# A change to a kernel

A Trainium2 kernel in raw Bass. Each change is traced through the code before it is run; then its result is given, and at the end why.

## The inputs

The reference program's inputs, by name, type and shape:

~~~text
x: float32 [32, 112, 256]
ctx_512: float32 [32, 375, 128]
L0_attn_W_in: float32 [768, 256]
L0_attn_W_out: float32 [256, 256]
L0_attn_W_g1: float32 [128, 256]
L0_attn_W_g2: float32 [256, 128]
L0_attn_ln_w: float32 [256]
L0_xattn_Wq: float32 [256, 256]
L0_xattn_bq: float32 [256]
L0_xattn_Wk: float32 [128, 256]
L0_xattn_bk: float32 [256]
L0_xattn_Wv: float32 [128, 256]
L0_xattn_bv: float32 [256]
L0_xattn_Wo: float32 [256, 256]
L0_xattn_bo: float32 [256]
L0_ffn_W1: float32 [1024, 256]
L0_ffn_b1: float32 [1024]
L0_ffn_W2: float32 [256, 1024]
L0_ffn_b2: float32 [256]
L0_ffn_scale: float32 []
~~~

## The kernel

This version passes the check below. Parts that the changes do not touch are left out, as marked.

~~~python
import numpy as np
import concourse.bass as bass
from concourse import mybir
from contextlib import ExitStack
F32 = mybir.dt.float32
BF16 = mybir.dt.bfloat16
F32R = mybir.dt.float32r
I32 = mybir.dt.int32
ALU = mybir.AluOpType
ACT = mybir.ActivationFunctionType
AX = mybir.AxisListType
B, S, E = 32, 112, 256
D = 128
H = E // D
KE = E // 128
SC, C = 375, 128
NH, DK = 16, 16
HID = 1024
EPS = 1e-5
GELU = "gelu_and_others"
LOG_EXP = "natural_log_exp_and_others"
LEFT = [[(0, 1, 112, 64, 63)], [(0, 2, 64, 32, 31)], [(0, 3, 32, 16, 15)], [(0, 7, 16, 8, 7)]]
RIGHT = [[(64, 1, 112, 48, 63)], [(32, 2, 64, 16, 31), (48, 1, 112, 16, 31)], [(16, 3, 32, 16, 15)], [(8, 7, 16, 8, 7)]]
BASE = 8
BASE_CUT = 3
LEVELS = len(LEFT) + 1
LOG_MAX = 20.0
GATE_MAX = 40.0
SEG = 4
GT = 2 * S
GROUPS = B // 2
def tokens_of(run):
    first, blocks, stride, length, _ = run
    return [first + n * stride + i for n in range(blocks) for i in range(length)]
# ... lines 35 to 59 left out
    own_batch = (batch_of[:, None] == np.arange(FT)[None, :] // S).astype(f)
    own_rows = np.repeat((row[:, None] % LR == np.arange(LR)[None, :]).astype(f)[:, :, None], E // LR, axis=2)
    return {"c_own_batch": own_batch, "c_own_rows": own_rows, "c_sel": sel, "c_vmask": vmask, "c_ident": ident, "c_masks": np.ascontiguousarray(masks), "c_keep": keep.reshape(128, SEG * S)}
def after(eng, sem, value):
    if not isinstance(value, int) or value > 0:
        eng.wait_ge(sem, value)
def apart(eng, m):
    eng.sem_inc(m.passed, 1)
def there(g, n):
    return not isinstance(g, int) or 0 <= g < n
def steps(eng, first, lo, hi, last, step):
    for g in range(first, lo):
        step(g, g // 2, g % 2)
    with eng.Fori(0, (hi - lo) // 2) as i:
        for k in range(2):
            step(i * 2 + (lo + k), i + lo // 2, k)
    for g in range(hi, last):
        step(g, g // 2, g % 2)
def blocks(seg, run):
    first, n, stride, length, _ = run
    a = seg[:, :, first:first + length]
    return bass.AP(tensor=a.tensor, offset=a.offset, ap=[list(a.ap[0]), list(a.ap[1]), [stride, n], list(a.ap[2])])
def cuts(seg, run):
    _, n, stride, length, cut = run
    a = seg[:, :, cut:cut + 1]
    return bass.AP(tensor=a.tensor, offset=a.offset, ap=[list(a.ap[0]), list(a.ap[1]), [stride, n], [0, length]])
class Memory:
    pass
def gla_phase(nc, m, ctx, io):
    def sb(name, shape, dt=F32):
        return ctx.enter_context(nc.sbuf_tensor(name, shape, dt))
    def sem(name):
        return ctx.enter_context(nc.semaphore(name))
    W = SEG * S
# ... lines 94 to 120 left out
    on = sb("on", [S, 2, E])
# ... lines 122 to 137 left out
    N = GROUPS
    def kinds(g):
        return [i for i in range(2) if there(g - 1 - i, N)]
    with nc.Block() as block:
        @block.sync
        def _(sp):
            sp.dma_start(w_in[:, :, :], io["W_inT"].rearrange("(k p) n -> p k n", p=128)).then_inc(s["w_here"], 16)
            sp.dma_start(w_g1[:, :, :], io["W_g1T"].rearrange("(k p) n -> p k n", p=128)).then_inc(s["w_here"], 16)
            sp.dma_start(w_g2[:, :], io["W_g2T"]).then_inc(s["w_here"], 16)
            sp.dma_start(w_out[:, :, :], io["W_outT"].rearrange("(k p) n -> p k n", p=128)).then_inc(s["w_here"], 16)
            sp.dma_start(ln_w[:, :], io["ln_w"]).then_inc(s["w_here"], 16)
            sp.dma_start(masks[:, :, :], io["c_masks"].rearrange("p (l n) -> p l n", l=LEVELS)).then_inc(s["w_here"], 16)
            sp.dma_start(keep[:, :], io["c_keep"]).then_inc(s["w_here"], 16)
            def step(g, half, k):
                if there(g + 2, N):
                    after(sp, s["v_ps"], g + 1)
                    apart(sp, m)
                    sp.dma_start(xT[k][:, :, :], io["xT"][:, :, bass.ds((g + 2) * GT, GT)].rearrange("k p n -> p k n")).then_inc(xT_in[k], 16)
                if there(g, N):
                    after(sp, s["r1_done"], g - 1)
                    apart(sp, m)
                    sp.dma_start(xr[k][:, :, :], io["x"][bass.ds(g * 2, 2), :, :].rearrange("b s e -> s b e")).then_inc(xr_in[k], 16)
            steps(sp, -2, 2, N - 2, N, step)
        WTS = 7 * 16
# ... lines 162 to 396 left out
        def _(pool):
            pool.wait_ge(s["zeroed"], 1)
            def step(g, half, k):
                n, nk = g + 1, 1 - k
                f = g + 2
                if there(f, N):
                    after(pool, s["hats_done"], f)
                    pool.wait_ge(s["f_done"], f + 1)
                    apart(pool, m)
                    pool.tensor_scalar(kk[:, :, :].rearrange("p g s -> p (g s)"), sg[:, 0, :], -1.0, 1.0, ALU.mult, ALU.add).then_inc(s["k_done"], 1)
                if there(g - 2, N):
                    pool.wait_ge(s["x1_done"], g - 1)
                    pool.tensor_tensor(m.xres[:, bass.ds((g - 2) * 2, 2), :], x1[k][:, :, :], m.bo_rows[:, :, :], ALU.add).then_inc(s["x1_kept"], 1)
                if there(f, N):
                    pool.wait_ge(s["dec_done"], f + 1)
                    pool.wait_ge(s["k_done"], f + 1)
                    pool.wait_ge(s["q_done"], f + 1)
                    after(pool, s["a_ps"], (f - 1) * LEVELS)
                    for l in range(LEVELS - 1):
                        for run in LEFT[l]:
                            pool.tensor_tensor(blocks(kh[k][:, l], run), blocks(kk, run), blocks(dec[:, l], run), ALU.mult)
                        for run in RIGHT[l]:
                            pool.tensor_tensor(blocks(qh[k][:, l], run), blocks(qq, run), blocks(dec[:, l], run), ALU.mult)
                    pool.tensor_tensor(qh[k][:, LEVELS - 1], qq[:, :, :], dec[:, LEVELS - 1], ALU.mult)
                    pool.tensor_tensor(kh[k][:, LEVELS - 1], kk[:, :, :], dec[:, LEVELS], ALU.mult).then_inc(s["hats_done"], 1)
            steps(pool, -2, 2, N - 2, N + 2, step)
K_PART = [0, 0, 1, 1, 0, 2]
Q_PART = [0, 1, 0, 1, 2, 0]
TERMS = len(K_PART)
SHIFT_ROW = TERMS * DK
CHUNK = [0, 128, SC - 128]
CHUNKS = len(CHUNK)
UNITS = NH // 4
SLOTS = UNITS * CHUNKS
VW = DK + 1
PIECES = 6
PAIRS = B // 2
def attention_phase(nc, m, ctx, io):
    def sb(name, shape, dt=F32):
        return ctx.enter_context(nc.sbuf_tensor(name, shape, dt))
    def sem(name):
        return ctx.enter_context(nc.semaphore("a_" + name))
    W = 4 * S
# ... lines 440 to 446 left out
    bq = sb("bq", [128, KE])
    bqs = sb("bqs", [128, KE])
# ... lines 449 to 457 left out
    KS = [sb(f"KS{k}", [SHIFT_ROW + 1, NH, 2 * SC], BF16) for k in range(2)]
    QS = [sb(f"QS{k}", [SHIFT_ROW + 1, NH, GT], BF16) for k in range(2)]
    V = [sb(f"V{k}", [128, 2, CHUNKS, NH, VW]) for k in range(2)]
    RING = 4
    EARLY = 2
    LAG = 2
    PT = [sb(f"PT{k}", [128, W]) for k in range(RING)]
    nm = sb("nm", [S, NH], BF16)
    mT = sb("mT", [NH, S], BF16)
    aT = sb("aT", [128, W])
    lz = sb("lz", [128, W])
    rz = sb("rz", [128, W])
# ... lines 470 to 475 left out
    rstd = sb("rstd_a", [S, 1])
    kscr = nc.dram_tensor("k_parts", (PAIRS, 3, KE, 128, 2 * SC), BF16, kind="Internal").ap()
    qscr = nc.dram_tensor("q_parts", (PAIRS, 3, KE, 128, GT), BF16, kind="Internal").ap()
    names = ("w_here ready bq_scaled ctxK_in ctxV_in k_ps q_ps v_ps k_sb q_sb v_sb k_rest k2 k3 q_rest q2 q3 "
             "kscr_in qscr_in stack_in max_ps max_done mT_ps mT_sb st_ps pt_done pv_ps aT_done zb_ps lz_done rz_done "
             "aN_done wo_ps r2_done st_done mv_done lnv_done rstd_done x2_done x2T_ps x2T_sb x2_kept").split()
    s = {n: sem(n) for n in names}
# ... lines 483 to 485 left out
    N = PAIRS
    NW = 8 * 16
    def pieces(p, j):
        if j == 0:
            todo = [("k", p + 2, (t, b), t * 2 + b) for t in range(KE) for b in range(2)] + [("q", p + 2, t, t) for t in range(KE)]
        else:
            todo = [("v", p + 1, (b, c), b * CHUNKS + c) for b in range(2) for c in range(CHUNKS)]
        return {2 * i: x + ((i % 2),) for i, x in enumerate(todo)}
    COUNT = {"k": 4, "q": 2, "v": 6}
    def maxima(b, j, slot, k):
        if slot < NH // 2 - EARLY:
            return (b + 1, 1 - j, k if j == 0 else 1 - k, 2 * (slot + EARLY))
        if slot >= SLOTS - EARLY:
            return (b + 2, j, 1 - k, 2 * (slot - SLOTS + EARLY))
        return (B, None, None, None)
    with nc.Block() as block:
        @block.sync
        def _(sp):
            for dst, src in ((wk[:, :], io["Wk"]), (wv[:, :], io["Wv"]), (wq[:, :, :], io["Wq"].rearrange("(k p) n -> p k n", p=128)),
                             (wo[:, :, :], io["Wo_units"]), (sel[:, :], io["c_sel"]), (vmask[:, :], io["c_vmask"]),
                             (bk[:, :], io["bk"]), (bq[:, :], io["bq"])):
                sp.dma_start(dst, src).then_inc(s["w_here"], 16)
            def step(p, half, k):
                nk = 1 - k
                def keep_tokens(b, j):
                    if there(b, B):
                        sp.wait_ge(s["x2_done"], b + 1)
                        for part in range(2):
                            first = 1 + 2 * LR * part
                            apart(sp, m)
                            sp.dma_start(m.lt[part, bass.ds(b, 1)].rearrange("a t e -> t (a e)"), x2[j][first:first + 2 * LR:2, :]).then_inc(lt_out[j], 16)
                if there(p + 1, N):
                    after(sp, s["v_ps"], (p + 1) * 6)
                    apart(sp, m)
                    sp.dma_start(ctxV[:, :], io["ctxT"][:, bass.ds((p + 1) * 2 * SC, 2 * SC)]).then_inc(s["ctxV_in"], 16)
                    after(sp, s["st_ps"], p * 2 * SLOTS)
                    apart(sp, m)
                    sp.wait_ge(s["kscr_in"], (p + 2) * 32)
                    apart(sp, m)
                    sp.wait_ge(s["qscr_in"], (p + 2) * 16)
                    for t in range(TERMS):
                        rows = slice(t * DK, (t + 1) * DK)
                        apart(sp, m)
                        sp.dma_start(KS[nk][rows, :, :], kscr[bass.ds(p + 1, 1), K_PART[t]].rearrange("a t (h d) n -> d (a t h) n", d=DK)).then_inc(s["stack_in"], 16)
                        apart(sp, m)
                        sp.dma_start(QS[nk][rows, :, :], qscr[bass.ds(p + 1, 1), Q_PART[t]].rearrange("a t (h d) n -> d (a t h) n", d=DK)).then_inc(s["stack_in"], 16)
                keep_tokens(p * 2 - 1, 1)
                if there(p + 2, N):
                    for t in range(KE):
                        sp.wait_ge(s["k3"], (p + 2) * 2 + t + 1)
                        apart(sp, m)
                        sp.dma_start(kscr[bass.ds(p + 2, 1), :, t].rearrange("a c p n -> p (a c) n"), kp[:, :, t, :]).then_inc(s["kscr_in"], 16)
                    sp.wait_ge(s["q3"], p + 3)
                    apart(sp, m)
                    sp.dma_start(qscr[bass.ds(p + 2, 1)].rearrange("a c t p n -> p (a c t) n"), qp[:, :, :, :].rearrange("p c t n -> p (c t) n")).then_inc(s["qscr_in"], 16)
                keep_tokens(p * 2, 0)
            steps(sp, -2, 2, N - 2, N + 1, step)
            for k in range(2):
                sp.wait_ge(lt_out[k], (B // 2) * 32)
        @block.tensor
        def _(pe):
# ... lines 547 to 574 left out
            def step(p, half, k):
                nk = 1 - k
                for j in range(2):
                    b = p * 2 + j
                    work = pieces(p, j)
                    for slot in range(SLOTS):
                        if there(b, B):
                            n = b * SLOTS + slot
                            if slot == 0:
                                pe.wait_ge(mrow_in[j], (p + 1) * 16)
                            after(pe, s["pt_done"], n - 1)
                            u, c = slot // CHUNKS, slot % CHUNKS
                            for i in range(4):
                                at = j * SC + CHUNK[c]
# ... lines 589 to 640 left out
            steps(pe, -2, 2, N - 2, N + 1, step)
        @block.vector
        def _(dve):
            dve.wait_ge(s["w_here"], NW)
            dve.memset(pv_bank[:, :], 0.0)
            dve.tensor_copy(idb[:, :], m.ident[:, :])
            for k in range(2):
                dve.memset(KS[k][SHIFT_ROW:SHIFT_ROW + 1, :, :], 1.0)
                for j in range(2):
                    for c in range(CHUNKS):
                        dve.tensor_copy(V[k][:, j, c, :, DK:DK + 1], vmask[:, c:c + 1].to_broadcast([128, NH, 1]))
            dve.tensor_scalar(bqs[:, :], bq[:, :], DK ** -0.5, None, ALU.mult).then_inc(s["ready"], 1)
            def step(p, half, k):
                for j in range(2):
                    b = p * 2 + j
                    for slot in range(SLOTS):
                        a, _, _, first = maxima(b, j, slot, k)
                        if there(a, B):
                            for h in (first, first + 1):
                                dve.wait_ge(s["max_ps"], a * NH + h + 1)
                                if h == 0:
                                    after(dve, s["mT_ps"], a)
                                dve.tensor_reduce(nm[:, h:h + 1], mx_bank[h % 2][0:S, 0:SC], AX.X, ALU.max, negate=True).then_inc(s["max_done"], 1)
                        if there(p + 2, N):
                            q = p + 2
                            for t in range(KE):
                                if j == 0 and slot == (7, 11)[t]:
                                    dve.wait_ge(s["k_rest"], q * 2 + t + 1)
                                    dve.tensor_copy(kp[:, 1, t, :], kr[:, t, :]).then_inc(s["k2"], 1)
                            if j == 1 and slot == 4:
                                dve.wait_ge(s["q_rest"], q + 1)
                                dve.tensor_copy(qp[:, 1], qr[:, :, :]).then_inc(s["q2"], 1)
                        if there(b - 1, B):
                            if slot == 5:
                                dve.wait_ge(s["rz_done"], b)
                                after(dve, s["wo_ps"], b - 1)
                                dve.tensor_tensor(aN[:, :], aT[:, :], rz[:, :], ALU.mult).then_inc(s["aN_done"], 1)
                            if slot == 7:
                                dve.wait_ge(s["wo_ps"], b)
                                dve.tensor_tensor(r2[:, :], misc[0:S, 0:E], m.xres[:, bass.ds(b - 1, 1), :].rearrange("p a e -> p (a e)"), ALU.add).then_inc(s["r2_done"], 1)
                                dve.wait_ge(s["r2_done"], b)
                                dve.bn_stats(st[:, :], r2[:, :]).then_inc(s["st_done"], 1)
                                dve.wait_ge(s["st_done"], b)
                                apart(dve, m)
                                dve.bn_aggr(mv[:, :], st[:, :]).then_inc(s["mv_done"], 1)
                            if slot == 10:
                                dve.wait_ge(s["rstd_done"], b)
                                after(dve, s["x2T_ps"], b - 2)
                                after(dve, s["x2_kept"], b - 2)
                                if there(b - 3, B):
                                    dve.wait_ge(lt_out[1 - j], ((b - 1) // 2 if isinstance(b, int) else p + j - 1) * 32)
                                dve.tensor_scalar(x2[1 - j][:, :], r2[:, :], mv[:, 0:1], rstd[:, 0:1], ALU.subtract, ALU.mult).then_inc(s["x2_done"], 1)
            steps(dve, -2, 2, N - 2, N + 1, step)
# ... lines 694 to 762 left out
        def _(pool):
            def step(p, half, k):
                if there(p + 2, N):
                    q = p + 2
                    for t in range(KE):
                        pool.wait_ge(s["k_sb"], q * 4 + 2 * t + 2)
                        pool.tensor_tensor(kr[:, t, :], kf[:, t, :], kp[:, 0, t, :], ALU.subtract).then_inc(s["k_rest"], 1)
                        pool.wait_ge(s["k2"], q * 2 + t + 1)
                        pool.tensor_tensor(kp[:, 2, t, :], kr[:, t, :], kp[:, 1, t, :], ALU.subtract).then_inc(s["k3"], 1)
                    pool.wait_ge(s["q_sb"], q * 2 + 2)
                    pool.tensor_tensor(qr[:, :, :], qf[:, :, :], qp[:, 0], ALU.subtract).then_inc(s["q_rest"], 1)
                    pool.wait_ge(s["q2"], q + 1)
                    pool.tensor_tensor(qp[:, 2], qr[:, :, :], qp[:, 1], ALU.subtract).then_inc(s["q3"], 1)
                for j in range(2):
                    b = p * 2 + j - 1
                    if there(b, B):
                        pool.wait_ge(s["x2_done"], b + 1)
                        pool.tensor_tensor(m.xres[:, bass.ds(b, 1), :].rearrange("p a e -> p (a e)"), x2[1 - j][:, :], m.b2_rows[:, :], ALU.add).then_inc(s["x2_kept"], 1)
            steps(pool, -2, 2, N - 2, N + 1, step)
FB = 4
FT = FB * S
FGROUPS = B // FB
LR = 4
TILES = HID // 128
def ffn_phase(nc, m, ctx, io):
    def sb(name, shape, dt=F32):
        return ctx.enter_context(nc.sbuf_tensor(name, shape, dt))
    def sem(name):
        return ctx.enter_context(nc.semaphore("f_" + name))
    R = FB * LR
    WCOLS = KE * HID
    assert WCOLS == TILES * E
    w_raw = sb("w_raw", [128, WCOLS])
    w1 = [sb(f"w1{i}", [128, KE, HID], F32R) for i in range(2)]
    w2 = [sb(f"w2{i}", [128, TILES, E], F32R) for i in range(2)]
    x = [sb(f"xp{i}", [128, KE, FT], F32R) for i in range(2)]
    odd1 = [sb(f"odd1{i}", [128, KE, 3, 32], F32R) for i in range(2)]
    odd2 = [sb(f"odd2{i}", [128, KE, 224], F32R) for i in range(2)]
    b1 = sb("b1", [128, TILES])
    scale = sb("scale", [128, 1])
    own_batch = sb("own_batch", [128, FT])
    own_rows = sb("own_rows", [128, LR, E // LR])
    even1 = sb("even1", [96, LR, E])
# ... lines 806 to 808 left out
    even2 = sb("even2", [128, E])
    spread = sb("spread", [128, LR, E // LR])
    spread2 = [sb(f"spread2{i}", [128, LR, E // LR], F32R) for i in range(2)]
    tm = sb("tm", [128, FT])
    tmp = [sb(f"tmp{i}", [128, FT], F32R) for i in range(2)]
    HRING = 4
    h = sb("h", [128, HRING, FT])
    hT = [sb(f"hT{i}", [128, TILES, FT], F32R) for i in range(2)]
    r3 = sb("r3", [S, FB, E])
    x3 = sb("x3", [S, FB, E])
    st = sb("st_f", [S, FB, 6])
    mv = sb("mv_f", [S, FB, 2])
    lnv = sb("lnv_f", [S, FB])
    rstd = sb("rstd_f", [S, FB])
    names = ("w_here w2_here cleared zeroed w1h_done w2h_done w1_low w2_low even1_in even2_in xh_done x_low evens_high evens_done "
             "odd1_done odd2_done c_ps cm_done cs_high cs_done h_ps gelu_done hh_done h_low t_ps tm_done tmh_done tm_low "
             "spread_done spread_high spread_low y_ps r3_done st_done mv_done lnv_done rstd_done x3_done out_done").split()
    s = {n: sem(n) for n in names}
    h_bank = [m.bank[0], m.bank[1], m.bank[6], m.bank[7]]
    c_bank, t_bank, y_bank = m.bank[2], m.bank[3], m.bank[4:6]
    N = FGROUPS
    NW = 5 * 16
    def steps1(eng, step):
        for g in range(-1, 2):
            step(g)
        with eng.Fori(2, N - 1) as g:
            step(g)
        for g in range(N - 1, N + 1):
            step(g)
    def high(eng, out, a):
        return eng.tensor_copy(out, a)
    with nc.Block() as block:
        @block.sync
        def _(sp):
            for dst, src in ((w_raw[:, :].rearrange("p (k n) -> p k n", k=KE), io["W1T"].rearrange("(k p) n -> p k n", p=128)),
                             (b1[:, :], io["b1"]), (scale[:, :], io["scale"]), (own_batch[:, :], io["c_own_batch"]),
                             (own_rows[:, :, :], io["c_own_rows"])):
                sp.dma_start(dst, src).then_inc(s["w_here"], 16)
            sp.wait_ge(s["zeroed"], 1)
            sp.wait_ge(s["w1_low"], 1)
            sp.dma_start(w_raw[:, :].rearrange("p (k n) -> p k n", k=TILES), io["W2T"].rearrange("(k p) n -> p k n", p=128)).then_inc(s["w2_here"], 16)
            def step(g):
                if there(g + 1, N):
                    n = g + 1
                    after(sp, s["evens_done"], n)
                    for q in range(3):
                        for i in range(LR):
                            apart(sp, m)
                            sp.dma_start(even1[32 * q + i:32 * q + R:LR, i, :], m.lt[0, bass.ds(n * FB, FB), i, :]).then_inc(s["even1_in"], 16)
                    after(sp, s["spread_done"], n)
                    for r in range(LR):
                        apart(sp, m)
                        sp.dma_start(even2[32 * r:32 * r + R, :], m.lt[1, bass.ds(n * FB, FB), :, :].rearrange("b i e -> (b i) e")).then_inc(s["even2_in"], 16)
                if there(g - 1, N):
                    sp.wait_ge(s["x3_done"], g)
                    apart(sp, m)
                    sp.dma_start(io["out"][bass.ds((g - 1) * FB, FB), :, :].rearrange("b s e -> s b e"), x3[:, :, :]).then_inc(s["out_done"], 16)
            steps1(sp, step)
            sp.wait_ge(s["out_done"], N * 16)
        @block.tensor
        def _(pe):
            pe.wait_ge(s["w1_low"], 1)
            pe.wait_ge(s["zeroed"], 1)
            def product(out, a, b, start, stop):
                for i, (x, y) in enumerate(((0, 0), (1, 0), (0, 1))):
                    mm = pe.matmul(out, a[x], b[y], start=start and i == 0, stop=stop and i == 2)
                return mm
            def outputs(g, y):
                for b in range(2):
                    out = y_bank[y][0:S, b * E:(b + 1) * E]
                    tok = slice((y * 2 + b) * S, (y * 2 + b + 1) * S)
                    for t in range(TILES):
                        product(out, [a[:, t, tok] for a in hT], [a[:, t, :] for a in w2], t == 0, False)
                    if y == 0 and b == 0:
                        pe.wait_ge(s["tm_low"], g + 1)
                        pe.wait_ge(s["spread_low"], g + 1)
                    mm = product(out, [a[:, tok] for a in tmp], [a[:, :, :].rearrange("p i n -> p (i n)") for a in spread2], False, True)
                mm.then_inc(s["y_ps"], 1)
            def step(g):
                if there(g, N):
                    for t in range(TILES):
                        after(pe, s["gelu_done"], g * TILES + t + 1 - len(h_bank))
                        out = h_bank[t % len(h_bank)][:, 0:FT]
                        for e in range(KE):
                            cols = slice(t * 128, (t + 1) * 128)
                            product(out, [a[:, e, cols] for a in w1], [a[:, e, :] for a in x], e == 0, False)
                        if t == 0:
                            pe.wait_ge(s["cs_done"], g + 1)
                            pe.wait_ge(s["evens_done"], g + 1)
                        pe.matmul(out, evens[:, t // 2, (t % 2) * 128:(t % 2 + 1) * 128], cs[:, :], start=False, stop=True).then_inc(s["h_ps"], 1)
                    pe.wait_ge(s["odd2_done"], g + 1)
                    after(pe, s["tm_done"], g)
                    for r in range(LR):
                        for e in range(KE):
                            pe.wait_ge(s["h_low"], g * TILES + 2 * r + e + 1)
                            mm = product(t_bank[:, 0:FT], [a[:, e, 96 - 32 * r:224 - 32 * r] for a in odd2], [a[:, 2 * r + e, :] for a in hT],
                                         r == 0 and e == 0, r == LR - 1 and e == KE - 1)
                    mm.then_inc(s["t_ps"], 1)
                    if isinstance(g, int) and g == 0:
                        pe.wait_ge(s["w2_low"], 1)
                    after(pe, s["r3_done"], 2 * g)
                    outputs(g, 0)
                if there(g + 1, N):
                    pe.wait_ge(s["odd1_done"], g + 2)
                    for e in range(KE):
                        mm = product(c_bank[0:96, 0:FT], [a[:, e, :, :].rearrange("p q n -> p (q n)") for a in odd1], [a[:, e, :] for a in x], e == 0, e == KE - 1)
                    mm.then_inc(s["c_ps"], 1)
                if there(g, N):
                    outputs(g, 1)
            steps1(pe, step)
        @block.vector
        def _(dve):
            dve.memset(even1[:, :, :], 0.0)
            dve.memset(even2[:, :], 0.0).then_inc(s["cleared"], 1)
            dve.wait_ge(s["cleared"], 1)
            for i in range(2):
                dve.tensor_copy(odd1[i][:, :, :, :].rearrange("p e q n -> p (e q n)"), even2[:, 0:KE * 96])
                for e in range(KE):
                    cp = dve.tensor_copy(odd2[i][:, e, :], even2[:, 0:224])
            cp.then_inc(s["zeroed"], 1)
            dve.wait_ge(s["w_here"], NW)
            raw = w_raw[:, :].rearrange("p (k n) -> p k n", k=KE)
            high(dve, w1[0][:, :, :], raw).then_inc(s["w1h_done"], 1)
            dve.wait_ge(s["w1h_done"], 1)
            dve.tensor_tensor(w1[1][:, :, :], raw, w1[0][:, :, :], ALU.subtract).then_inc(s["w1_low"], 1)
            def step(g):
                if there(g - 1, N):
                    after(dve, s["x3_done"], g - 1)
# ... lines 937 to 949 left out
                if there(g, N):
# ... lines 951 to 958 left out
                    high(dve, spread2[0][:, :, :], spread[:, :, :]).then_inc(s["spread_high"], 1)
                    dve.wait_ge(s["spread_high"], g + 1)
                    dve.tensor_tensor(spread2[1][:, :, :], spread[:, :, :], spread2[0][:, :, :], ALU.subtract).then_inc(s["spread_low"], 1)
                    for t in range(TILES):
                        dve.wait_ge(s["gelu_done"], g * TILES + t + 1)
                        high(dve, hT[0][:, t, :], h[:, t % HRING, :]).then_inc(s["hh_done"], 1)
                if there(g + 1, N):
                    after(dve, s["h_ps"], (g + 1) * TILES)
                    after(dve, s["odd2_done"], g + 1)
                    high(dve, x[0][:, :, :], m.x1T[:, :, bass.ds((g + 1) * FT, FT)]).then_inc(s["xh_done"], 1)
                if isinstance(g, int) and g == -1:
                    dve.wait_ge(s["w2_here"], 16)
                    high(dve, w2[0][:, :, :], w_raw[:, :].rearrange("p (k n) -> p k n", k=TILES)).then_inc(s["w2h_done"], 1)
                if there(g, N):
                    dve.wait_ge(s["t_ps"], g + 1)
                    dve.scalar_tensor_tensor(tm[:, :], t_bank[:, 0:FT], scale[:, 0:1], own_batch[:, :], ALU.mult, ALU.mult).then_inc(s["tm_done"], 1)
                    dve.wait_ge(s["tm_done"], g + 1)
                    high(dve, tmp[0][:, :], tm[:, :]).then_inc(s["tmh_done"], 1)
                    dve.wait_ge(s["tmh_done"], g + 1)
                    dve.tensor_tensor(tmp[1][:, :], tm[:, :], tmp[0][:, :], ALU.subtract).then_inc(s["tm_low"], 1)
                if there(g + 1, N):
                    dve.wait_ge(s["even1_in"], (g + 2) * LR * 3 * 16)
                    high(dve, evens[:, :, :], even1[:, :, :]).then_inc(s["evens_high"], 1)
                    dve.wait_ge(s["evens_high"], g + 2)
                    dve.tensor_tensor(evens[32:64, :, :], even1[32:64, :, :], evens[32:64, :, :], ALU.subtract).then_inc(s["evens_done"], 1)
# ... lines 984 to 986 left out
                    high(dve, cs[:, :], cm[:, :]).then_inc(s["cs_high"], 1)
                    dve.wait_ge(s["cs_high"], g + 2)
                    dve.tensor_tensor(cs[64:96, :], cm[64:96, :], cs[64:96, :], ALU.subtract).then_inc(s["cs_done"], 1)
                if there(g - 1, N):
                    dve.wait_ge(s["rstd_done"], g)
                    after(dve, s["out_done"], (g - 1) * 16)
                    for b in range(FB):
                        ts = dve.tensor_scalar(x3[:, b, :], r3[:, b, :], mv[:, b, 0:1], rstd[:, b:b + 1], ALU.subtract, ALU.mult)
                    ts.then_inc(s["x3_done"], 1)
            steps1(dve, step)
        @block.scalar
        def _(act):
            act.wait_ge(s["w_here"], NW)
            def odd(first, part, e):
                return x[part][:, e, :].rearrange("p (b s) -> p b s", b=FB)[:, :, first:first + 2 * LR:2]
            def step(g):
                if there(g, N):
                    act.preload_act_table_set(GELU)
                    for t in range(TILES):
                        act.wait_ge(s["h_ps"], g * TILES + t + 1)
                        after(act, s["h_low"], g * TILES + t + 1 - HRING)
                        act.activation(h[:, t % HRING, :], h_bank[t % len(h_bank)][:, 0:FT], ACT.Gelu, bias=b1[:, t:t + 1]).then_inc(s["gelu_done"], 1)
                        if t == 0:
                            for part in range(2):
                                for e in range(KE):
                                    cp = act.activation(odd2[part][:, e, 96:96 + R].rearrange("p (b i) -> p b i", b=FB), odd(10, part, e), ACT.Copy)
                            cp.then_inc(s["odd2_done"], 1)
                if there(g + 1, N):
                    act.wait_ge(s["x_low"], g + 2)
                    after(act, s["c_ps"], g + 1)
                    for part in range(2):
                        for e in range(KE):
                            a = odd(2, part, e)
                            src = bass.AP(tensor=a.tensor, offset=a.offset, ap=[list(a.ap[0]), [0, 3], list(a.ap[1]), list(a.ap[2])])
                            cp = act.activation(odd1[part][:, e, :, 0:R].rearrange("p q (b i) -> p q b i", b=FB), src, ACT.Copy)
                    cp.then_inc(s["odd1_done"], 1)
                if there(g - 1, N):
                    act.preload_act_table_set(LOG_EXP)
                    act.wait_ge(s["mv_done"], g)
                    act.activation(lnv[:, :], mv[:, :, 1], ACT.Ln, bias=m.eps[0:S, :]).then_inc(s["lnv_done"], 1)
                    act.wait_ge(s["lnv_done"], g)
                    after(act, s["x3_done"], g - 1)
                    act.activation(rstd[:, :], lnv[:, :], ACT.Exp, scale=-0.5).then_inc(s["rstd_done"], 1)
            steps1(act, step)
        @block.gpsimd
        def _(pool):
            def step(g):
                if there(g, N):
                    for t in range(TILES):
                        pool.wait_ge(s["hh_done"], g * TILES + t + 1)
                        pool.tensor_tensor(hT[1][:, t, :], h[:, t % HRING, :], hT[0][:, t, :], ALU.subtract).then_inc(s["h_low"], 1)
                if there(g + 1, N):
                    pool.wait_ge(s["xh_done"], g + 2)
                    pool.tensor_tensor(x[1][:, :, :], m.x1T[:, :, bass.ds((g + 1) * FT, FT)], x[0][:, :, :], ALU.subtract).then_inc(s["x_low"], 1)
                if isinstance(g, int) and g == -1:
                    pool.wait_ge(s["w2h_done"], 1)
                    pool.tensor_tensor(w2[1][:, :, :], w_raw[:, :].rearrange("p (k n) -> p k n", k=TILES), w2[0][:, :, :], ALU.subtract).then_inc(s["w2_low"], 1)
            steps1(pool, step)
def setup_phase(nc, m, ctx, io):
    def sb(name, shape, dt=F32):
        return ctx.enter_context(nc.sbuf_tensor(name, shape, dt))
    with ExitStack() as own:
        here = own.enter_context(nc.semaphore("s_here"))
        filled = own.enter_context(nc.semaphore("s_filled"))
        spread = own.enter_context(nc.semaphore("s_spread"))
        rows_ps = own.enter_context(nc.semaphore("s_rows_ps"))
        kept = own.enter_context(nc.semaphore("s_kept"))
        m.passed = ctx.enter_context(nc.semaphore("passed"))
        wo = own.enter_context(nc.sbuf_tensor("s_wo", [128, KE, E], F32))
        bv = own.enter_context(nc.sbuf_tensor("s_bv", [128, KE], F32))
        bvs = own.enter_context(nc.sbuf_tensor("s_bvs", [128, KE, S], F32))
        row = own.enter_context(nc.sbuf_tensor("s_row", [1, 2 * E], F32))
        ones = own.enter_context(nc.sbuf_tensor("s_ones", [128, S], F32))
        with nc.Block() as block:
            @block.sync
            def _(sp):
                sp.dma_start(m.ident[:, :], io["c_ident"]).then_inc(here, 16)
                sp.dma_start(wo[:, :, :], io["Wo"].rearrange("(k p) n -> p k n", p=128)).then_inc(here, 16)
                sp.dma_start(bv[:, :], io["bv"]).then_inc(here, 16)
                sp.dma_start(row[0:1, 0:E], io["bo"].rearrange("(a n) -> a n", a=1)).then_inc(here, 16)
                sp.dma_start(row[0:1, E:2 * E], io["b2"].rearrange("(a n) -> a n", a=1)).then_inc(here, 16)
            @block.vector
            def _(dve):
                dve.memset(m.eps[:, :], EPS)
                dve.memset(m.one[:, :], 1.0)
                dve.memset(ones[:, :], 1.0).then_inc(filled, 1)
                dve.wait_ge(filled, 1)
                dve.wait_ge(here, 5 * 16)
                for e in range(KE):
                    ts = dve.tensor_scalar(bvs[:, e, :], ones[:, :], bv[:, e:e + 1], None, ALU.mult)
                ts.then_inc(spread, 1)
                dve.wait_ge(rows_ps, 1)
                for b in range(2):
                    cp = dve.tensor_copy(m.bo_rows[:, b, :], m.bank[0][0:S, 0:E])
                cp.then_inc(kept, 1)
                dve.tensor_copy(m.b2_rows[:, :], m.bank[1][0:S, 0:E]).then_inc(kept, 1)
                dve.wait_ge(kept, 2)
            @block.tensor
            def _(pe):
                pe.wait_ge(spread, 1)
                for e in range(KE):
                    pe.matmul(m.bank[0][0:S, 0:E], bvs[:, e, :], wo[:, e, :], start=(e == 0), stop=False)
                pe.matmul(m.bank[0][0:S, 0:E], ones[0:1, :], row[0:1, 0:E], start=False, stop=True)
                pe.matmul(m.bank[1][0:S, 0:E], ones[0:1, :], row[0:1, E:2 * E], start=True, stop=True).then_inc(rows_ps, 1)
def program(nc, io):
    with ExitStack() as ctx:
        m = Memory()
        m.bank = [ctx.enter_context(nc.psum_tensor(f"bank{i}", [128, 512], F32)) for i in range(8)]
        m.ident = ctx.enter_context(nc.sbuf_tensor("ident", [128, 128], F32))
        m.eps = ctx.enter_context(nc.sbuf_tensor("eps", [128, 1], F32))
        m.one = ctx.enter_context(nc.sbuf_tensor("one", [128, 1], F32))
        m.bo_rows = ctx.enter_context(nc.sbuf_tensor("bo_rows", [S, 2, E], F32))
        m.b2_rows = ctx.enter_context(nc.sbuf_tensor("b2_rows", [S, E], F32))
        m.xres = ctx.enter_context(nc.sbuf_tensor("xres", [S, B, E], F32))
        m.lt = nc.dram_tensor("lora_tokens", (2, B, LR, E), F32, kind="Internal").ap()
        m.x1T = ctx.enter_context(nc.sbuf_tensor("x1T", [128, KE, B * S], F32))
# ... lines 1103 to 1128 left out
def kernel(**inputs):
# ... lines 1130 to 1133 left out
    io = {k: nc.dram_tensor("in_" + k, v.shape, mybir.dt.from_np(v.dtype), kind="ExternalInput").ap() for k, v in arrays.items()}
    io["out"] = nc.dram_tensor("out", (B, S, E), F32, kind="ExternalOutput").ap()
# ... lines 1136 to 1139 left out
~~~

## The check

Each version is built for the chip and then run in the instruction-level simulator with its race detector on. The run must end, and the outputs must be finite and agree with the reference within bounds. A version can fail by a data race, a semaphore race, a deadlock, NaN or inf, wrong values, a read of memory that it has not written, or a refusal by the build. The simulator fills memory that was never written with NaN and refuses most reads of bytes that still belong to an earlier tile.

## Change 1, to the kernel above

~~~diff
--- before.py
+++ after.py
@@ -642,18 +642,22 @@
         @block.vector
         def _(dve):
             dve.wait_ge(s["w_here"], NW)
+            dve.tensor_scalar(bqs[:, :], bq[:, :], DK ** -0.5, None, ALU.mult).then_inc(s["ready"], 1)
             dve.memset(pv_bank[:, :], 0.0)
             dve.tensor_copy(idb[:, :], m.ident[:, :])
-            for k in range(2):
+            def ones(k):
                 dve.memset(KS[k][SHIFT_ROW:SHIFT_ROW + 1, :, :], 1.0)
                 for j in range(2):
                     for c in range(CHUNKS):
                         dve.tensor_copy(V[k][:, j, c, :, DK:DK + 1], vmask[:, c:c + 1].to_broadcast([128, NH, 1]))
-            dve.tensor_scalar(bqs[:, :], bq[:, :], DK ** -0.5, None, ALU.mult).then_inc(s["ready"], 1)
             def step(p, half, k):
                 for j in range(2):
                     b = p * 2 + j
                     for slot in range(SLOTS):
+                        if isinstance(p, int) and p == -1 and j == 1 and slot == SLOTS - EARLY - 1:
+                            ones(0)
+                        if isinstance(p, int) and p == 0 and j == 0 and slot == SLOTS - EARLY - 1:
+                            ones(1)
                         a, _, _, first = maxima(b, j, slot, k)
                         if there(a, B):
                             for h in (first, first + 1):
@@ -797,7 +801,7 @@
     w2 = [sb(f"w2{i}", [128, TILES, E], F32R) for i in range(2)]
     x = [sb(f"xp{i}", [128, KE, FT], F32R) for i in range(2)]
     odd1 = [sb(f"odd1{i}", [128, KE, 3, 32], F32R) for i in range(2)]
-    odd2 = [sb(f"odd2{i}", [128, KE, 224], F32R) for i in range(2)]
+    odd2 = sb("odd2", [128, KE, FB, LR])
     b1 = sb("b1", [128, TILES])
     scale = sb("scale", [128, 1])
     own_batch = sb("own_batch", [128, FT])
@@ -811,8 +815,7 @@
     spread2 = [sb(f"spread2{i}", [128, LR, E // LR], F32R) for i in range(2)]
     tm = sb("tm", [128, FT])
     tmp = [sb(f"tmp{i}", [128, FT], F32R) for i in range(2)]
-    HRING = 4
-    h = sb("h", [128, HRING, FT])
+    h = sb("h", [128, TILES, FT])
     hT = [sb(f"hT{i}", [128, TILES, FT], F32R) for i in range(2)]
     r3 = sb("r3", [S, FB, E])
     x3 = sb("x3", [S, FB, E])
@@ -844,9 +847,7 @@
                              (b1[:, :], io["b1"]), (scale[:, :], io["scale"]), (own_batch[:, :], io["c_own_batch"]),
                              (own_rows[:, :, :], io["c_own_rows"])):
                 sp.dma_start(dst, src).then_inc(s["w_here"], 16)
-            sp.wait_ge(s["zeroed"], 1)
-            sp.wait_ge(s["w1_low"], 1)
-            sp.dma_start(w_raw[:, :].rearrange("p (k n) -> p k n", k=TILES), io["W2T"].rearrange("(k p) n -> p k n", p=128)).then_inc(s["w2_here"], 16)
+            sp.wait_ge(s["cleared"], 1)
             def step(g):
                 if there(g + 1, N):
                     n = g + 1
@@ -859,6 +860,9 @@
                     for r in range(LR):
                         apart(sp, m)
                         sp.dma_start(even2[32 * r:32 * r + R, :], m.lt[1, bass.ds(n * FB, FB), :, :].rearrange("b i e -> (b i) e")).then_inc(s["even2_in"], 16)
+                if isinstance(g, int) and g == -1:
+                    sp.wait_ge(s["w1_low"], 1)
+                    sp.dma_start(w_raw[:, :].rearrange("p (k n) -> p k n", k=TILES), io["W2T"].rearrange("(k p) n -> p k n", p=128)).then_inc(s["w2_here"], 16)
                 if there(g - 1, N):
                     sp.wait_ge(s["x3_done"], g)
                     apart(sp, m)
@@ -867,8 +871,6 @@
             sp.wait_ge(s["out_done"], N * 16)
         @block.tensor
         def _(pe):
-            pe.wait_ge(s["w1_low"], 1)
-            pe.wait_ge(s["zeroed"], 1)
             def product(out, a, b, start, stop):
                 for i, (x, y) in enumerate(((0, 0), (1, 0), (0, 1))):
                     mm = pe.matmul(out, a[x], b[y], start=start and i == 0, stop=stop and i == 2)
@@ -878,6 +880,8 @@
                     out = y_bank[y][0:S, b * E:(b + 1) * E]
                     tok = slice((y * 2 + b) * S, (y * 2 + b + 1) * S)
                     for t in range(TILES):
+                        if y == 0 and b == 0:
+                            pe.wait_ge(s["h_low"], g * TILES + t + 1)
                         product(out, [a[:, t, tok] for a in hT], [a[:, t, :] for a in w2], t == 0, False)
                     if y == 0 and b == 0:
                         pe.wait_ge(s["tm_low"], g + 1)
@@ -886,6 +890,8 @@
                 mm.then_inc(s["y_ps"], 1)
             def step(g):
                 if there(g, N):
+                    if isinstance(g, int) and g == 0:
+                        pe.wait_ge(s["w1_low"], 1)
                     for t in range(TILES):
                         after(pe, s["gelu_done"], g * TILES + t + 1 - len(h_bank))
                         out = h_bank[t % len(h_bank)][:, 0:FT]
@@ -898,11 +904,11 @@
                         pe.matmul(out, evens[:, t // 2, (t % 2) * 128:(t % 2 + 1) * 128], cs[:, :], start=False, stop=True).then_inc(s["h_ps"], 1)
                     pe.wait_ge(s["odd2_done"], g + 1)
                     after(pe, s["tm_done"], g)
-                    for r in range(LR):
-                        for e in range(KE):
-                            pe.wait_ge(s["h_low"], g * TILES + 2 * r + e + 1)
-                            mm = product(t_bank[:, 0:FT], [a[:, e, 96 - 32 * r:224 - 32 * r] for a in odd2], [a[:, 2 * r + e, :] for a in hT],
-                                         r == 0 and e == 0, r == LR - 1 and e == KE - 1)
+                    pe.wait_ge(s["gelu_done"], (g + 1) * TILES)
+                    for e in range(KE):
+                        for r in range(LR):
+                            mm = pe.matmul(t_bank[32 * r:32 * r + R, 0:FT], odd2[:, e, :, :].rearrange("p b i -> p (b i)"), h[:, 2 * r + e, :],
+                                           start=(e == 0), stop=(e == KE - 1), skip_group_check=True)
                     mm.then_inc(s["t_ps"], 1)
                     if isinstance(g, int) and g == 0:
                         pe.wait_ge(s["w2_low"], 1)
@@ -918,19 +924,11 @@
             steps1(pe, step)
         @block.vector
         def _(dve):
-            dve.memset(even1[:, :, :], 0.0)
-            dve.memset(even2[:, :], 0.0).then_inc(s["cleared"], 1)
+            dve.memset(t_bank[:, :], 0.0)
             dve.wait_ge(s["cleared"], 1)
             for i in range(2):
-                dve.tensor_copy(odd1[i][:, :, :, :].rearrange("p e q n -> p (e q n)"), even2[:, 0:KE * 96])
-                for e in range(KE):
-                    cp = dve.tensor_copy(odd2[i][:, e, :], even2[:, 0:224])
+                cp = dve.tensor_copy(odd1[i][:, :, :, :].rearrange("p e q n -> p (e q n)"), even2[:, 0:KE * 96])
             cp.then_inc(s["zeroed"], 1)
-            dve.wait_ge(s["w_here"], NW)
-            raw = w_raw[:, :].rearrange("p (k n) -> p k n", k=KE)
-            high(dve, w1[0][:, :, :], raw).then_inc(s["w1h_done"], 1)
-            dve.wait_ge(s["w1h_done"], 1)
-            dve.tensor_tensor(w1[1][:, :, :], raw, w1[0][:, :, :], ALU.subtract).then_inc(s["w1_low"], 1)
             def step(g):
                 if there(g - 1, N):
                     after(dve, s["x3_done"], g - 1)
@@ -959,16 +957,16 @@
                     high(dve, spread2[0][:, :, :], spread[:, :, :]).then_inc(s["spread_high"], 1)
                     dve.wait_ge(s["spread_high"], g + 1)
                     dve.tensor_tensor(spread2[1][:, :, :], spread[:, :, :], spread2[0][:, :, :], ALU.subtract).then_inc(s["spread_low"], 1)
+                    if isinstance(g, int) and g == 0:
+                        dve.wait_ge(s["w2_here"], 16)
+                        high(dve, w2[0][:, :, :], w_raw[:, :].rearrange("p (k n) -> p k n", k=TILES)).then_inc(s["w2h_done"], 1)
                     for t in range(TILES):
                         dve.wait_ge(s["gelu_done"], g * TILES + t + 1)
-                        high(dve, hT[0][:, t, :], h[:, t % HRING, :]).then_inc(s["hh_done"], 1)
+                        high(dve, hT[0][:, t, :], h[:, t, :]).then_inc(s["hh_done"], 1)
                 if there(g + 1, N):
                     after(dve, s["h_ps"], (g + 1) * TILES)
                     after(dve, s["odd2_done"], g + 1)
                     high(dve, x[0][:, :, :], m.x1T[:, :, bass.ds((g + 1) * FT, FT)]).then_inc(s["xh_done"], 1)
-                if isinstance(g, int) and g == -1:
-                    dve.wait_ge(s["w2_here"], 16)
-                    high(dve, w2[0][:, :, :], w_raw[:, :].rearrange("p (k n) -> p k n", k=TILES)).then_inc(s["w2h_done"], 1)
                 if there(g, N):
                     dve.wait_ge(s["t_ps"], g + 1)
                     dve.scalar_tensor_tensor(tm[:, :], t_bank[:, 0:FT], scale[:, 0:1], own_batch[:, :], ALU.mult, ALU.mult).then_inc(s["tm_done"], 1)
@@ -987,6 +985,12 @@
                     high(dve, cs[:, :], cm[:, :]).then_inc(s["cs_high"], 1)
                     dve.wait_ge(s["cs_high"], g + 2)
                     dve.tensor_tensor(cs[64:96, :], cm[64:96, :], cs[64:96, :], ALU.subtract).then_inc(s["cs_done"], 1)
+                if isinstance(g, int) and g == -1:
+                    dve.wait_ge(s["w_here"], NW)
+                    raw = w_raw[:, :].rearrange("p (k n) -> p k n", k=KE)
+                    high(dve, w1[0][:, :, :], raw).then_inc(s["w1h_done"], 1)
+                    dve.wait_ge(s["w1h_done"], 1)
+                    dve.tensor_tensor(w1[1][:, :, :], raw, w1[0][:, :, :], ALU.subtract).then_inc(s["w1_low"], 1)
                 if there(g - 1, N):
                     dve.wait_ge(s["rstd_done"], g)
                     after(dve, s["out_done"], (g - 1) * 16)
@@ -996,27 +1000,30 @@
             steps1(dve, step)
         @block.scalar
         def _(act):
-            act.wait_ge(s["w_here"], NW)
-            def odd(first, part, e):
-                return x[part][:, e, :].rearrange("p (b s) -> p b s", b=FB)[:, :, first:first + 2 * LR:2]
+            act.wait_ge(s["zeroed"], 1)
+            def odd(part, e):
+                return x[part][:, e, :].rearrange("p (b s) -> p b s", b=FB)[:, :, 2:2 + 2 * LR:2]
             def step(g):
                 if there(g, N):
+                    if isinstance(g, int) and g == 0:
+                        act.wait_ge(s["w_here"], NW)
                     act.preload_act_table_set(GELU)
                     for t in range(TILES):
                         act.wait_ge(s["h_ps"], g * TILES + t + 1)
-                        after(act, s["h_low"], g * TILES + t + 1 - HRING)
-                        act.activation(h[:, t % HRING, :], h_bank[t % len(h_bank)][:, 0:FT], ACT.Gelu, bias=b1[:, t:t + 1]).then_inc(s["gelu_done"], 1)
+                        after(act, s["h_low"], (g - 1) * TILES + t + 1)
+                        act.activation(h[:, t, :], h_bank[t % len(h_bank)][:, 0:FT], ACT.Gelu, bias=b1[:, t:t + 1]).then_inc(s["gelu_done"], 1)
                         if t == 0:
-                            for part in range(2):
-                                for e in range(KE):
-                                    cp = act.activation(odd2[part][:, e, 96:96 + R].rearrange("p (b i) -> p b i", b=FB), odd(10, part, e), ACT.Copy)
+                            after(act, s["t_ps"], g)
+                            for e in range(KE):
+                                tok = m.x1T[:, e, bass.ds(g * FT, FT)].rearrange("p (b s) -> p b s", b=FB)
+                                cp = act.activation(odd2[:, e], tok[:, :, 10:10 + 2 * LR:2], ACT.Copy)
                             cp.then_inc(s["odd2_done"], 1)
                 if there(g + 1, N):
                     act.wait_ge(s["x_low"], g + 2)
                     after(act, s["c_ps"], g + 1)
                     for part in range(2):
                         for e in range(KE):
-                            a = odd(2, part, e)
+                            a = odd(part, e)
                             src = bass.AP(tensor=a.tensor, offset=a.offset, ap=[list(a.ap[0]), [0, 3], list(a.ap[1]), list(a.ap[2])])
                             cp = act.activation(odd1[part][:, e, :, 0:R].rearrange("p q (b i) -> p q b i", b=FB), src, ACT.Copy)
                     cp.then_inc(s["odd1_done"], 1)
@@ -1030,11 +1037,13 @@
             steps1(act, step)
         @block.gpsimd
         def _(pool):
+            pool.memset(even1[:, :, :], 0.0)
+            pool.memset(even2[:, :], 0.0).then_inc(s["cleared"], 1)
             def step(g):
                 if there(g, N):
                     for t in range(TILES):
                         pool.wait_ge(s["hh_done"], g * TILES + t + 1)
-                        pool.tensor_tensor(hT[1][:, t, :], h[:, t % HRING, :], hT[0][:, t, :], ALU.subtract).then_inc(s["h_low"], 1)
+                        pool.tensor_tensor(hT[1][:, t, :], h[:, t, :], hT[0][:, t, :], ALU.subtract).then_inc(s["h_low"], 1)
                 if there(g + 1, N):
                     pool.wait_ge(s["xh_done"], g + 2)
                     pool.tensor_tensor(x[1][:, :, :], m.x1T[:, :, bass.ds((g + 1) * FT, FT)], x[0][:, :, :], ALU.subtract).then_inc(s["x_low"], 1)
~~~

### Trace

1. The diff, in order.
- Attention, vector: the `bqs` tensor_scalar with `ready` moves ahead of the `pv_bank` memset and the `idb` copy. The ones fills of `KS[k]` row 96 and of the last column of `V[k]` move into `step`, at p=-1, j=1, slot 9 and p=0, j=0, slot 9.
- FFN buffers: `odd2` becomes one plain F32 [128, 2, 4, 4] tensor; `h` grows from 4 to 8 slots.
- Sync: the pre-loop waits on `zeroed` and `w1_low` become one wait on `cleared`; the W2 load moves into step -1, after the even loads.
- Tensor: the initial waits on `w1_low` and `zeroed` go. `w1_low` returns at g=0, `h_low` is waited in `outputs`, and the t product becomes eight F32 matmuls into four partition strips of `t_bank`.
- Vector: the `even1`/`even2` memsets leave, a `t_bank` memset arrives, the w1 split moves to the end of step -1, the w2 split to g=0.
- Scalar: first wait is `zeroed`; `w_here` moves to g=0; `odd2` is copied from `m.x1T`.
- Pool: clears `even1`, `even2` and increments `cleared`.

2. `ready` now covers only `bqs`. Can a reader of `idb` or `pv_bank` start too soon? `idb` presumably serves the `nm` transpose, which follows `max_done`, issued later on the vector queue; a pv product comes later still. The tensor waits are left out, so no fault is shown here.

3. `ones(0)` at p=-1, j=1, slot 9. Scores of b=0 first use KS[0] row 96 at p=0. The maxima of a=0 end at b=-1, slot 5 (first = 2*(5+2) = 14), so `mrow_in` alone does not order the fill. At slots 10 and 11 of b=-1 the vector reduces a=1, heads 0 to 3, giving `max_done` 17 to 20 after `ones(0)`. With two `mx_bank` banks, the tensor engine would need 17 before refilling for head 2, ahead of b=0. That wait lies in the omitted part, so the ordering is plausible and unproved. `ones(1)` at p=0, slot 9 precedes p=1 by more than a batch of maxima. The SP stack loads write rows 0 to 95 only, so they do not meet row 96.

4. New `t_bank` product. R = 16; output strips are partitions 0-15, 32-47, 64-79, 96-111, 448 columns, 1792 bytes, inside one bank. Each strip is its own quadrant. The Trainium skill's PSUM page states that a first matmul clears bits over the bank times the quadrants written, so the four e=0 starts do not clear one another, and e=1 adds. Both operands are F32. The rows between strips keep the memset zero, and `tm` reads all 128 rows as zero there. Is the memset ahead of the matmul? The vector queue runs memset, copies, `zeroed`; scalar waits on `zeroed`, then `odd1_done`; tensor waits on `odd1_done` in step -1. That chain closes it.

5. `h` reuse. Scalar at g waits `h_low` >= (g-1)*8+t+1: g=0 gives at most 0, no wait; g=1, t=0 gives 1; g=7, t=7 gives 56. The tensor read of `h` in the t product precedes the next group's `h_ps` on the same queue, and the next gelu waits on that `h_ps`. `odd2` rewrite waits `t_ps` >= g. These hold. `hT[1]` is guarded by the new `h_low` wait at each t when y=0, b=0; later uses follow it.

6. Could the moved weight splits deadlock? Step -1: pool makes `x_low` after `xh_done`, then waits `w2h_done`. Scalar makes `odd1_done`, tensor `c_ps`; vector finishes `cs`, splits w1, increments `w1_low`. SP has issued the even loads, waits `w1_low`, loads W2 into `w_raw` after both readers have finished. Vector at g=0 waits `w2_here` and splits, which frees pool for `w2_low` and then `h_low`. Tensor waits `w1_low`, then `gelu_done` 8, then `w2_low`. Nothing needed before the w2 split comes from pool after its `w2h_done` wait, in the printed lines. No cycle appears.

7. Removed SP wait on `zeroed`. What did it guard? The vector still runs `dve.tensor_copy(odd1[i]..., even2[:, 0:KE * 96])` for i = 0, 1, which reads `even2` columns 0 to 191 on all 128 partitions. It does so after `dve.wait_ge(s["cleared"], 1)`. SP now also waits only `sp.wait_ge(s["cleared"], 1)`. Both are released by the same pool increment.

8. Follow SP at g=-1, n=0. `after(sp, s["evens_done"], n)` with 0 emits no wait. Twelve `even1` loads are issued, each preceded by `apart`, which is `eng.sem_inc(m.passed, 1)`: an increment, not a wait. `after(sp, s["spread_done"], n)` with 0 again emits none. Then four loads write `even2[32 * r:32 * r + R, :]`, columns 0 to 255, rows 0-15, 32-47, 64-79, 96-111. The W2 block's `w1_low` wait comes after these four.

9. Does anything else order the copies before those loads? SP waits on nothing from the vector between `cleared` and the `even2` loads. In the other direction the vector waits for no `even2_in` before the copies. So a DMA write and a vector read of `even2` share bytes with no edge. Before, SP's `zeroed` wait stood on the copy's completion and closed exactly this. If the load lands first, `odd1` would also take token values where zeros are expected; the unordered pair comes first.

10. Is it only a matter of timing? The twelve earlier loads make the copies likely to finish sooner, but issue delay is no order. A race detector that tracks waits should report it on every schedule.

11. Remaining places. `even1`: pool clears it, SP loads after `cleared`, and `evens` is read after `even1_in`. Pool's two memsets touch different tensors and the later one carries the increment. The scalar `b1` read has `w_here` at g=0; `eps` dates from setup. Net space growth is 7168 bytes for `h` less 2*2*224*4 - 128 = 3456 for `odd2`, about 3.6 KiB; the total cannot be formed from what is printed.

12. Weighing. The certain fault is the `even2` pair: vector copies reading against SP loads writing, both released by `cleared`. The attention ordering in step 3 is only an unseen possibility. The forecast is a data race at the start of the FFN phase, while the values may well come out right.

Verdict before the run: it fails with a data race (chance of passing: 6 in 100).

### Result

The version failed with a data race.

~~~text
RaceCondition: Single-core race (core 0)
WRITE(even2) without proper synchronization with prior op READ(even2) which is DVE instruction #1301, but this WRITE is only synchronized with DVE instructions through #1298. The current op is SDMA packets on HWDGE queue of SP (qSPDynamicHW) engines 0,1,2,3,4,5,6,7,8,9,10,11,12,13,14,15 (#389 on engine 0).
Prior Instruction I-8613 : DVE TensorCopy out=[dt.float32r@odd11_set:[[192, 128], [1, 192]]] in=[dt.float32@even2_set:[[256, 128], [1, 192]]]  update:S[f_zeroed]++1
Current Instruction I-7596 :  SP DMACopy out=[dt.float32@even2_set:[[256, 16], [1, 256]]] in=[dt.float32@lora_tokens_set+32768:[[256, 16], [1, 256]]] queue=qSPDynamicHW mode=Copy oob_is_err=True cce_op=AluOpType.bypass single_packet=False ant_dge_precooked=True  update:S[f_even2_in]+=16
~~~

## Trying a fix

Steps 7 to 9 found it: WRITE(even2) is the SP load I-7596; DVE #1301 is the odd11 copy I-8613, incrementing `zeroed`, while the write is ordered only through #1298. The repair must restore that edge; ahead of the `even2` loads it leaves the `even1` loads released by `cleared`.

~~~diff
--- before.py
+++ after.py
@@ -858,4 +858,6 @@
                             sp.dma_start(even1[32 * q + i:32 * q + R:LR, i, :], m.lt[0, bass.ds(n * FB, FB), i, :]).then_inc(s["even1_in"], 16)
                     after(sp, s["spread_done"], n)
+                    if isinstance(g, int) and g == -1:
+                        sp.wait_ge(s["zeroed"], 1)
                     for r in range(LR):
                         apart(sp, m)
~~~

The second copy carries `zeroed` and follows the first on the vector queue, so every `even2` load now comes after both reads. The vector needs only pool's `cleared` to get there, so no cycle arises, and no count or space changes. The `even1` loads need only pool's memset. A later race in the new F32 product, the moved splits or omitted lines could still show, but the printed chains close, so a pass is likely. Chance of passing: 85 in 100.

The patched version failed with a data race.

~~~text
RaceCondition: Single-core race (core 0)
READ(own_batch) without proper synchronization with prior op WRITE(own_batch) that updates f_w_here to 64, but this READ only waited on f_w_here >= 0. The prior op is SDMA packets on HWDGE queue of SP (qSPDynamicHW) engines 0,1,2,3,4,5,6,7,8,9,10,11,12,13,14,15 (#375 on engine 0).
Prior Instruction I-7568 :  SP DMACopy out=[dt.float32@own_batch_set:[[448, 128], [1, 448]]] in=[dt.float32@in_c_own_batch_set:[[448, 128], [1, 448]]] queue=qSPDynamicHW mode=Copy oob_is_err=True cce_op=AluOpType.bypass single_packet=False ant_dge_precooked=True  update:S[f_w_here]+=16
[cut]
~~~

### A second try, on top of the first

The `even2` race is gone; it hid another fault. READ(own_batch) has waited on `f_w_here` only to 0, while I-7568, the fourth of the five SP loads, raises it to 64. The message is cut before the reader. Printed scalar, tensor and pool code has no `own_batch` read, so the reader is likely the vector's `cm` computation in the left-out lines 984 to 986, ahead of the `cs` copy. The change deleted the vector's `w_here` wait before its loop and put it in step -1 after the `cs` block, where the w1 split begins; `cm` already runs earlier in that step. The repair must wait for all five loads, NW = 80, before that read. Placing the wait right after `evens_done` orders every later vector reader and leaves the split at its new position.

~~~diff
--- before.py
+++ after.py
@@ -982,4 +982,6 @@
                     dve.wait_ge(s["evens_high"], g + 2)
                     dve.tensor_tensor(evens[32:64, :, :], even1[32:64, :, :], evens[32:64, :, :], ALU.subtract).then_inc(s["evens_done"], 1)
+                    if isinstance(g, int) and g == -1:
+                        dve.wait_ge(s["w_here"], NW)
                     dve.wait_ge(s["c_ps"], g + 2)
                     dve.scalar_tensor_tensor(cm[:, :], c_bank[0:96, 0:FT], scale[0:96, 0:1], own_batch[0:96, :], ALU.mult, ALU.mult).then_inc(s["cm_done"], 1)
@@ -989,5 +991,4 @@
                     dve.tensor_tensor(cs[64:96, :], cm[64:96, :], cs[64:96, :], ALU.subtract).then_inc(s["cs_done"], 1)
                 if isinstance(g, int) and g == -1:
-                    dve.wait_ge(s["w_here"], NW)
                     raw = w_raw[:, :].rearrange("p (k n) -> p k n", k=KE)
                     high(dve, w1[0][:, :, :], raw).then_inc(s["w1h_done"], 1)
~~~

The wait for 80 now precedes the likely `cm` read, and the same queue carries it forward to the w1 split and the later `scale` and `own_rows` reads. SP issues the five loads before waiting on anything in this phase, so the earlier wait cannot form a cycle; the count is unchanged. The chief risk is a reader elsewhere in the omitted lines, or a numerical or ordering fault later in the rewritten F32 product. Both seem smaller than the chance of a pass. Chance of passing: 87 in 100.

The patched version passed the check.

The patched version passed; it was not run on a chip. The patch cures the fault. The message is cut before the reader, but the context of the second patch prints the line that computes `cm`. It reads `own_batch[0:96, :]`, and of the vector's printed reads of `own_batch` it alone runs in step -1. Given up is any overlap of that work with the W1 load, which shares `w_here`. The printed lines show no further place to mend.

## Why change 1 failed

The rule comes from the messages, and the Trainium skill's architecture overview says that engines run in parallel and that unsynchronized access is a real hazard. Two engines released by one increment are not ordered against each other. In the first kernel `sp.wait_ge(s["zeroed"], 1)` protected these bytes.

The second rule concerns a load and its reader: a constant loaded on the HWDGE queue of SP may be read only after a wait that covers its load. In the first kernel the vector's `dve.wait_ge(s["w_here"], NW)` stood before the loop and covered all of step -1. Because five loads share `w_here`, the full NW is the count that shows them landed.

Both hazards are real on a chip. By the printed lines the `even2` race would not change the output while the token values are finite (not run on a chip): they could stay only in padding columns 16 to 31 of each `odd1` strip, and the rows of `cs` made from those columns meet rows of `evens` that are zero. An `own_batch` read ahead of its load would take whatever the memory held.

The trace in hindsight. The forecast of a data race at the start of the FFN phase was right. Steps 7 to 9 decided it: the shared `cleared` release, the `after` calls that emit nothing at 0, and four loads issued ahead of the `w1_low` wait.

Recounted and holding: 12 `even1` loads, `max_done` 17 to 20, the scalar's wait on `h_low` at most 56, and 7168 - 3456 = 3712 bytes.

The trace missed the second fault. Step 1 records that the w1 split moves to the end of step -1, but not that the vector's `w_here` wait moves with it. Step 11 checked that semaphore only for the scalar read of `b1`, and step 12 weighed only the `even2` pair and the attention ordering.

Steps 2 and 3 rested on left-out tensor lines, and step 3 called its ordering "plausible and unproved". The pass of the patched version found no race there, no deadlock of the kind step 6 asked about, and no lack of space.

To carry over. When a buffer's clearing moves to another engine and a wait is renamed to match, check whether the old wait also covered a reader of that buffer. A semaphore that releases both the reader and the next writer orders neither against the other. When a wait on a shared load semaphore moves later, list every reader of every buffer that it covered, not only the one it moves with.
